# A change to a kernel

A Trainium2 kernel in raw Bass. Each change is traced through the code before it is run; then its result is given, and at the end why.

## The inputs

From the reference program:

~~~python
kernel_name = 'mk_conv_seq_d2_conv_nhwc512_17ea09'
~~~

The reference program's inputs, by name, type and shape:

~~~text
x: float32 [8, 32, 32, 512]
L0_conv_gn_scale: float32 [512]
L0_conv_gn_bias: float32 [512]
L0_conv_w_qkv: float32 [512, 1536]
L0_conv_b_qkv: float32 [1536]
L0_conv_w_out: float32 [512, 512]
L0_conv_b_out: float32 [512]
L1_conv_ln_g: float32 [512]
L1_conv_ln_b: float32 [512]
L1_conv_wq: float32 [512, 512]
L1_conv_bq: float32 [512]
L1_conv_wv: float32 [512, 512]
L1_conv_bv: float32 [512]
L1_conv_dw_w: float32 [512, 1, 7, 7]
L1_conv_dw_b: float32 [512]
L1_conv_pw_w: float32 [2, 512, 1, 1]
L1_conv_mq_w: float32 [512, 512]
L1_conv_mq_b: float32 [512]
L1_conv_mk_w: float32 [512, 512]
L1_conv_mk_b: float32 [512]
L1_conv_mv_w: float32 [512, 512]
L1_conv_mv_b: float32 [512]
L1_conv_mo_w: float32 [512, 512]
L1_conv_mo_b: float32 [512]
L1_conv_mlp_w: float32 [512, 512]
L1_conv_mlp_b: float32 [512]
~~~

## The kernel

This version passes the check below. Parts that the changes do not touch are left out, as marked.

~~~python
from contextlib import ExitStack
import concourse.bass as bass
from concourse import mybir
F32 = mybir.dt.float32
F32R = mybir.dt.float32r
ACT = mybir.ActivationFunctionType
ALU = mybir.AluOpType
AX = mybir.AxisListType.X
P = 128
B = 8
TOK = 1024
C = 512
CT = C // P
TT = TOK // P
NH = 8
HD = C // NH
HALF = TOK // 2
# ... lines 18 to 24 left out
class Region:
    def __init__(self, nc, start, end):
        self.nc, self.at, self.end = nc, start, end
    def take(self, name, shape, dt=F32):
        size = 4
        for n in shape[1:]:
            size *= n
        size = (size + 31) // 32 * 32
        assert self.at + size <= self.end, (name, self.at + size - self.end)
        t = self.nc.alloc_sbuf_tensor_at(name, shape, dt, offset=self.at)
        self.at += size
        return t
def raw(ap):
    return ap.bitcast(F32)
def own_half(h):
# ... lines 40 to 51 stand in the diff
    pool.affine_select(out=ident[:], in_=ident[:], compare_op=ALU.not_equal, fill=1.0, base=0,
                       pattern=[[-1, P]], channel_multiplier=1).then_inc(done, 1)
def layer0(nc, x, gn_scale, gn_bias, w_qkv, b_qkv, w_out, b_out, x2, n_images=B):
    NB = TOK // 256
    U = NH * TT
    QSCALE = 1.0 / HD
    with ExitStack() as ctx:
        def sem(name):
            return ctx.enter_context(nc.semaphore("a_" + name))
        ps = ctx.enter_context(nc.psum_tensor("a_ps", [P, 8, 512], F32))
        R = Region(nc, SB_START, SB_END)
        wqh = R.take("wqkv_hi", [P, CT, 3 * C], F32R)
        wql = R.take("wqkv_lo", [P, CT, 3 * C], F32R)
        woh = R.take("wout_hi", [P, CT, C], F32R)
        wol = R.take("wout_lo", [P, CT, C], F32R)
        ident = R.take("a_ident", [P, P])
        group = R.take("a_group", [P, P])
        bout = R.take("a_bout", [P, C])
# ... lines 70 to 74 left out
        neg_max = R.take("a_neg_max", [P, U])
        row_sum = R.take("a_row_sum", [P, U])
        row_inv = R.take("a_row_inv", [P, U])
        fold_t = R.take("a_fold_t", [P, 256])
        fold_r = R.take("a_fold_r", [P, 2, 256])
# ... lines 80 to 86 stand in the diff
        work = R.at
        prob = R.take("a_prob", [P, 2, TOK])
        split = R.at
        ph = R.take("a_ph", [P, 2, TT, 256], F32R)
        pl = R.take("a_pl", [P, 2, TT, 256], F32R)
# ... lines 92 to 103 stand in the diff
        W = Region(nc, work, split)
        rows = W.take("a_rows", [20, P])
        bo_raw = W.take("a_bo_raw", [P, C])
        bv_wide = W.take("a_bv_wide", [P, CT, P])
        wq_ld, wo_ld, wql_ok = [sem(f"s_wq{k}") for k in range(CT)], sem("s_wo"), sem("s_wql")
        ld, cst, spl, pe_s, chn = sem("s_ld"), sem("s_cst"), sem("s_spl"), sem("s_pe"), sem("s_chn")
        x_ld = [sem(f"x_ld{i}") for i in range(TT)]
        r_ld = [sem(f"r_ld{i}") for i in range(TT)]
        o_st = sem("o_st")
        s_ld = [sem(f"s_ld{i}") for i in range(2)]
        xt_ps, xt_sb, bn_ok, bn_ag = sem("xt_ps"), sem("xt_sb"), sem("bn_ok"), sem("bn_ag")
        st_ok, st_ps, var_ok, rstd_ok = sem("st_ok"), sem("st_ps"), sem("var_ok"), sem("rstd_ok")
        chain = sem("chain")
        xn_ok, xh_ok, xl_ok = sem("xn_ok"), sem("xh_ok"), sem("xl_ok")
        pr_ps, qk_sb, vh_ok, vl_ok = sem("pr_ps"), sem("qk_sb"), sem("vh_ok"), sem("vl_ok")
        staged, score, max_ok, exp_ok = sem("staged"), sem("score"), sem("max_ok"), sem("exp_ok")
        tr_ps, ph_ok, pl_ok, inv_ok = sem("tr_ps"), sem("ph_ok"), sem("pl_ok"), sem("inv_ok")
        av_ps, fold_cp, fold_add, att_ok = sem("av_ps"), sem("fold_cp"), sem("fold_add"), sem("att_ok")
        ah_ok, al_ok, out_ps, res_ok, out_ok = sem("ah_ok"), sem("al_ok"), sem("out_ps"), sem("res_ok"), sem("out_ok")
        cleared = [*x_ld, *r_ld, o_st, *s_ld, xt_ps, xt_sb, bn_ok, bn_ag, st_ok, st_ps, var_ok, rstd_ok, chain,
                   xn_ok, xh_ok, xl_ok, pr_ps, qk_sb, vh_ok, vl_ok, staged, score, max_ok, exp_ok, tr_ps, ph_ok,
                   pl_ok, inv_ok, av_ps, fold_cp, fold_add, att_ok, ah_ok, al_ok, out_ps, res_ok, out_ok]
        nums = [s.num for s in cleared]
        assert sorted(nums) == list(range(min(nums), max(nums) + 1))
        groups = [("qk", m, s) for m in (0, 4) for s in range(2)] + [("v", t, 0) for t in range(TT)]
        groups += [("qk", m, s) for m in (1, 5, 2, 6, 3, 7) for s in range(2)]
        qk_upto = [sum(g[0] == "qk" for g in groups[:n]) for n in range(len(groups) + 1)]
# ... lines 131 to 138 stand in the diff
                mm = pe.transpose(ps[:, t % 4, c * P:(c + 1) * P], xtok[:, t, c * P:(c + 1) * P], ident[:])
            return mm
        def keep_tile(act, t):
            return act.activation(xt[:, :, t * P:(t + 1) * P], ps[:, t % 4, :].rearrange("p (c n) -> p c n", c=CT),
                                  ACT.Copy)
        def average(pe):
            return pe.matmul(ps[:, 0, 0:8], group[:], small[:, 0:8], start=True, stop=True)
        def stats(dve, s):
            for c in range(CT):
                dve.bn_stats(bn[:, c, s, :], xt[:, c, s * HALF:(s + 1) * HALF]).then_inc(bn_ok, 1)
        def moments(dve, link):
            dve.wait_ge(bn_ok, 2 * CT)
            for c in range(CT):
                dve.bn_aggr(mv[:, c, :], bn[:, c, :, :].rearrange("p s k -> p (s k)")).then_inc(bn_ag, 1)
            dve.wait_ge(bn_ag, CT)
            link(dve.tensor_tensor(small[:, 16:20], mv[:, :, 0], mv[:, :, 0], ALU.mult))
            dve.tensor_copy(small[:, 0:4], mv[:, :, 0]).then_inc(st_ok, 1)
            dve.tensor_tensor(small[:, 4:8], small[:, 16:20], mv[:, :, 1], ALU.add).then_inc(st_ok, 1)
        def variance(dve, link):
            dve.wait_ge(st_ps, 1)
            link(dve.tensor_copy(small[:, 20:28], ps[:, 0, 0:8]))
            link(dve.tensor_tensor(small[:, 28:32], small[:, 20:24], small[:, 20:24], ALU.mult))
            link(dve.tensor_tensor(small[:, 28:32], small[:, 24:28], small[:, 28:32], ALU.subtract))
            dve.tensor_scalar(small[:, 28:32], small[:, 28:32], 0.0, 1e-6, ALU.max, ALU.add).then_inc(var_ok, 1)
        def affine(dve, link):
            dve.wait_ge(rstd_ok, 1)
            link(dve.tensor_tensor(small[:, 32:36], small[:, 32:36], vec[:, 0:4], ALU.mult))
            link(dve.tensor_tensor(small[:, 36:40], small[:, 20:24], small[:, 32:36], ALU.mult))
            link(dve.tensor_tensor(small[:, 36:40], vec[:, 4:8], small[:, 36:40], ALU.subtract))
        def normalise(dve, c):
            return dve.tensor_scalar(xt[:, c, :], xt[:, c, :], small[:, 32 + c:33 + c], small[:, 36 + c:37 + c],
                                     ALU.mult, ALU.add)
        def high(act, c):
# ... lines 172 to 180 stand in the diff
                else:
                    w, n = slice(2 * C, 3 * C), slice(m * P, (m + 1) * P)
                    pairs = ((xh[:, k, n], wqh[:, k, w]), (xh[:, k, n], wql[:, k, w]), (xl[:, k, n], wqh[:, k, w]))
# ... lines 184 to 190 stand in the diff
                for t in range(TT):
                    sp.dma_start(xtok[:, t, :], x[0, t * P:(t + 1) * P, :]).then_inc(x_ld[t], 16)
                sp.dma_start(rows[0:4, :], gn_scale.rearrange("(t p) -> t p", p=P)).then_inc(ld, 16)
                sp.dma_start(rows[4:8, :], gn_bias.rearrange("(t p) -> t p", p=P)).then_inc(ld, 16)
# ... lines 195 to 200 left out
            def _(pool):
                make_identity(pool, ident, cst)
# ... lines 203 to 215 left out
            def _(act):
                for t in range(TT):
                    act.wait_ge(xt_ps, t + 1)
                    keep_tile(act, t).then_inc(xt_sb, 1)
                for k in range(CT):
                    act.wait_ge(wq_ld[k], 16)
                    act.activation(wqh[:, k, :], wq_raw[:, k, :], ACT.Copy).then_inc(spl, 1)
                    act.wait_ge(xn_ok, k + 1)
                    high(act, k).then_inc(xh_ok, 1)
                act.wait_ge(wo_ld, 32)
                act.activation(woh[:], wo_raw[:], ACT.Copy).then_inc(spl, 1)
            @block.tensor
            def _(pe):
                pe.wait_ge(cst, 2)
                for t in range(TT):
                    pe.wait_ge(x_ld[t], 16)
                    if t >= 4:
                        pe.wait_ge(xt_sb, t - 3)
                    turn_tile(pe, t).then_inc(xt_ps, 1)
                pe.wait_ge(ld, 48)
                pe.transpose(ps[:, 4, 0:20], rows[:], ident[0:20, 0:20]).then_inc(pe_s, 1)
                pe.wait_ge(cst, 6)
                pe.wait_ge(st_ok, 2)
                average(pe).then_inc(st_ps, 1)
                pe.wait_ge(chn, 3)
                pe.wait_ge(wo_ld, 32)
                for k in range(CT):
# ... lines 243 to 252 stand in the diff
                def link(ins):
                    steps[0] += 1
                    ins.then_inc(chain, 1)
                    dve.wait_ge(chain, steps[0])
                for s in range(2):
                    dve.wait_ge(xt_sb, 4 * s + 4)
                    stats(dve, s)
                moments(dve, link)
# ... lines 261 to 264 left out
                dve.tensor_copy(bv_wide[:], vec[:, 16:20].unsqueeze(2).to_broadcast([P, CT, P])).then_inc(chn, 1)
                variance(dve, link)
                affine(dve, link)
                for c in range(CT):
                    normalise(dve, c).then_inc(xn_ok, 1)
                for k in range(CT):
# ... lines 271 to 273 left out
                    dve.wait_ge(xh_ok, k + 1)
                    low(dve, k).then_inc(xl_ok, 1)
                dve.wait_ge(spl, CT + 1)
                dve.tensor_tensor(wol[:], wo_raw[:], raw(woh[:]), ALU.subtract).then_inc(chn, 1)
                dve.wait_ge(pe_s, 2)
                dve.tensor_tensor(bout[:], ps[:, 5, :], bo_raw[:], ALU.add).then_inc(chn, 1)
        nc.all_engine_barrier(sems_to_clear=range(min(nums), max(nums) + 1))
        def image(i, after=None):
            with nc.Block() as block:
                @block.sync
                def _(sp):
                    for h in range(NH):
                        p, j = h // 2, h % 2
                        sp.wait_ge(qk_sb, 4 if p == 0 else 4 + 4 * p)
                        if h >= 2:
                            sp.wait_ge(score, TT * (h - 1))
                        for half in range(2):
                            rows_ = slice(HD * half, HD * half + HD)
                            sp.dma_start(raw(qs[rows_, j, :]), qk[own_half(h), p, :]).then_inc(s_ld[j], 16)
                            sp.dma_start(raw(kl[rows_, j, :]), qk[own_half(h), CT + p, :]).then_inc(s_ld[j], 16)
                    if after is not None:
                        for j in range(2):
# ... lines 296 to 316 stand in the diff
                                pe.wait_ge(x_ld[t], 16)
# ... lines 318 to 410 stand in the diff
                            h = b // NB
                            act.wait_ge(av_ps, b + 1)
                            if b >= 1:
                                act.wait_ge(fold_add, b)
                            act.activation(fold_t[own_half(h), :], ps[other_half(h), 6 + b % 2, 0:256], ACT.Copy)\
                                .then_inc(fold_cp, 1)
                            if b >= 2:
                                act.wait_ge(att_ok, b - 1)
                            act.activation(fold_r[own_half(h), b % 2, :], ps[own_half(h), 6 + b % 2, 256:512], ACT.Copy)\
                                .then_inc(fold_cp, 1)
                        if 2 <= i_ < U + 2:
                            u = i_ - 2
                            b = u // 2
                            for g in range(2):
                                n = 2 * u + g
                                act.wait_ge(tr_ps, n + 1)
                                if b >= 2:
                                    act.wait_ge(av_ps, b - 1)
                                act.activation(ph[:, b % 2, 4 * g:4 * g + 4, (u % 2) * P:(u % 2 + 1) * P],
                                               ps[:, 4 + n % 2, :].rearrange("p (k q) -> p k q", k=4),
                                               ACT.Copy).then_inc(ph_ok, 1)
                        if i_ < U:
                            act.wait_ge(max_ok, i_ + 1)
                            if i_ >= 2:
                                act.wait_ge(tr_ps, 2 * i_ - 2)
# ... lines 436 to 447 stand in the diff
                            keep_tile(act, t).then_inc(xt_sb, 1)
                        for c in range(CT):
                            act.wait_ge(xn_ok, c + 1)
                            high(act, c).then_inc(xh_ok, 1)
                @block.vector
                def _(dve):
                    steps = [0]
                    def link(ins):
                        steps[0] += 1
                        ins.then_inc(chain, 1)
                        dve.wait_ge(chain, steps[0])
# ... lines 459 to 465 stand in the diff
                            dve.wait_ge(score, i_ + 1)
                            dve.tensor_reduce(neg_max[:, i_:i_ + 1], ps[:, 2 * (i_ % 2):2 * (i_ % 2) + 2, :]
                                              .rearrange("p a b -> p (a b)"), AX, ALU.max, negate=True).then_inc(max_ok, 1)
                        if 6 <= i_ <= U + 4 and i_ % 2 == 0:
                            b = (i_ - 6) // 2
                            h = b // NB
                            dve.wait_ge(fold_cp, 2 * b + 2)
                            if b >= 2:
                                dve.wait_ge(att_ok, b - 1)
                            dve.tensor_tensor(fold_s[own_half(h), b % 2, :], ps[own_half(h), 6 + b % 2, 0:256],
                                              fold_t[own_half(h), :], ALU.add).then_inc(fold_add, 1)
                        if 2 <= i_ < U + 2:
                            u = i_ - 2
                            b = u // 2
                            for g in range(2):
                                n = 2 * u + g
                                here = (slice(None), b % 2, slice(4 * g, 4 * g + 4), slice((u % 2) * P, (u % 2 + 1) * P))
                                dve.wait_ge(ph_ok, n + 1)
                                dve.tensor_tensor(pl[here], ps[:, 4 + n % 2, :].rearrange("p (k q) -> p k q", k=4),
                                                  raw(ph[here]), ALU.subtract).then_inc(pl_ok, 1)
# ... lines 486 to 518 stand in the diff
                        j, n = h % 2, STAGE * h
                        hi = kh[:, j, :]
                        if 0 in parts:
                            pool.wait_ge(s_ld[j], 64 * (h // 2 + 1))
                            pool.tensor_scalar(hi, raw(qs[:, j, :]), 1.0, 0.0, ALU.mult, ALU.add).then_inc(staged, 1)
                            pool.wait_ge(staged, n + 1)
                            pool.tensor_tensor(qs[HD:P, j, :], raw(qs[HD:P, j, :]), raw(hi[HD:P, :]), ALU.subtract)\
                                .then_inc(staged, 1)
                            pool.wait_ge(staged, n + 2)
                        if 1 in parts:
                            pool.tensor_scalar(qs[0:HD, j, :], raw(hi[0:HD, :]), 1.0, 0.0, ALU.mult, ALU.add)\
                                .then_inc(staged, 1)
                            pool.wait_ge(staged, n + 3)
                            pool.tensor_scalar(hi, raw(kl[:, j, :]), 1.0, 0.0, ALU.mult, ALU.add).then_inc(staged, 1)
                            pool.wait_ge(staged, n + 4)
                        if 2 in parts:
                            pool.tensor_tensor(kl[:, j, :], raw(kl[:, j, :]), raw(hi), ALU.subtract).then_inc(staged, 1)
                            pool.wait_ge(staged, n + 5)
                    stage(0, (0, 1, 2))
                    stage(1, (0, 1, 2))
                    for b in range(U // 2):
                        h = b // NB
                        pool.wait_ge(fold_add, b + 1)
                        pool.wait_ge(fold_cp, 2 * b + 2)
                        pool.tensor_tensor(qk[own_half(h), h // 2, (b % NB) * 256:(b % NB + 1) * 256],
                                           fold_s[own_half(h), b % 2, :], fold_r[own_half(h), b % 2, :],
                                           ALU.mult).then_inc(att_ok, 1)
                        pool.wait_ge(att_ok, b + 1)
                        k, part = (b + 2) // NB, (b + 2) % NB
                        if 1 <= k <= NH - 2 and part < 3:
# ... lines 549 to 555 stand in the diff
                            pool.tensor_tensor(small[:, 32:36], small[:, 28:32], neg_half[:], ALU.pow)\
                                .then_inc(rstd_ok, 1)
                            pool.wait_ge(rstd_ok, 1)
        if n_images > 1:
# ... lines 560 to 566 left out
def layer1(nc, x2, ln_g, ln_b, wq, bq, wv, bv, dw_w, dw_b, pw_w, mq_w, mq_b, mk_w, mk_b, mv_w, mv_b,
           mo_w, mo_b, mlp_w, mlp_b, out, n_images=B):
    NK = NS
    KT = NK // P
    QG = 4
    GR = TT // QG
    U = NH * GR
    SLOTS = 4
# ... lines 575 to 586 left out
    with ExitStack() as ctx:
        def sem(name):
            return ctx.enter_context(nc.semaphore("b_" + name))
        ps = ctx.enter_context(nc.psum_tensor("b_ps", [P, 8, 512], F32))
        R = Region(nc, SB_START, SB_END)
# ... lines 592 to 594 left out
        ident = R.take("b_ident", [P, P])
# ... lines 596 to 617 left out
        row_inv = R.take("b_row_inv", [P, U * QG])
# ... lines 619 to 632 left out
        E = Region(nc, t_at, SB_END)
# ... lines 634 to 636 left out
        E = Region(nc, t_at, SB_END)
# ... lines 638 to 640 left out
        E = Region(nc, t_at, SB_END)
        xy = E.take("b_xy", [P, 2, NS])
        hx = E.take("b_hx", [P, NS])
        E = Region(nc, x_at, q_at)
# ... lines 645 to 648 left out
        E = Region(nc, l_at, t_at)
        qs = E.take("b_qs", [P, SLOTS, TOK], F32R)
        kh = E.take("b_kh", [P, SLOTS, NK], F32R)
        kl = E.take("b_kl", [P, SLOTS, NK], F32R)
        prob = E.take("b_prob", [P, 2, QG, NK])
        E = Region(nc, t_at, SB_END)
        ph = E.take("b_ph", [P, 2, KT, 512], F32R)
        pl = E.take("b_pl", [P, 2, KT, 512], F32R)
        z = Region(nc, l_at + 16384, t_at).take("b_z", [P, TT, C])
        E = Region(nc, t_at, SB_END)
# ... lines 659 to 674 left out
        o_st = [sem(f"o_st{j}") for j in range(2)]
# ... lines 676 to 698 left out
        def low(dve, t):
            return dve.tensor_tensor(xl[t // 4][:, t % 4, :], ln[t // 4][:, t % 4, :], raw(xh[t // 4][:, t % 4, :]),
                                     ALU.subtract)
# ... lines 702 to 706 left out
        def project(pe, s, c, k):
            n = slice(c * P, (c + 1) * P)
            return three(pe, ps[:, 4 * s + c, :], (xh[s][:, k, n], xl[s][:, k, n]),
                         (wh["wq"][:, k, :], wl["wq"][:, k, :]), k == 0, k == CT - 1)
        EARLY = 2
        with nc.Block() as block:
            @block.sync
            def _(sp):
# ... lines 715 to 727 left out
                for t in range(TT):
                    sp.dma_start(xs[:, t, :], x2[0, t * P:(t + 1) * P, :]).then_inc(x_ld[t], 16)
# ... lines 730 to 757 left out
            def _(act):
                act.wait_ge(w_ld["wq"], 16)
                act.activation(wh["wq"][:], raws["wq"][:], ACT.Copy).then_inc(hi_ok, 1)
                for t in range(4):
                    act.wait_ge(ln_ok, t + 1)
                    high(act, t).then_inc(xh_ok, 1)
                for g in range(12):
                    n, j = products[g // 4][0], g % 4
                    act.wait_ge(pe_s, 9 + g + 1)
                    act.activation(wh[n][:, j, :], ps[:, g % 8, :], ACT.Copy).then_inc(hi_ok, 1)
                    if g == 3:
                        act.wait_ge(w_ld["mo"], 16)
                        act.activation(wh["mo"][:], raws["mo"][:], ACT.Copy).then_inc(mo_hi, 1)
# ... lines 771 to 776 left out
            def _(pe):
# ... lines 778 to 787 left out
                pe.transpose(ps[:, 0, 0:40], rows[:], ident[0:40, 0:40]).then_inc(pe_s, 1)
# ... lines 789 to 801 left out
                pe.wait_ge(xh_ok, 4)
                pe.wait_ge(xl_ok, 4)
# ... lines 804 to 822 left out
            def _(dve):
# ... lines 824 to 829 left out
                dve.tensor_tensor(wl["wq"][:], raws["wq"][:], raw(wh["wq"][:]), ALU.subtract).then_inc(wt_sb, 1)
# ... lines 831 to 847 left out
                for t in range(4):
                    dve.wait_ge(xh_ok, t + 1)
                    low(dve, t).then_inc(xl_ok, 1)
                for g in range(12):
# ... lines 852 to 855 left out
                    if g == 3:
                        dve.wait_ge(mo_hi, 1)
                        dve.tensor_tensor(wl["mo"][:], raws["mo"][:], raw(wh["mo"][:]), ALU.subtract).then_inc(wt_sb, 1)
                        for k in range(CT):
                            dve.wait_ge(mlp_hi, k + 1)
                            dve.scalar_tensor_tensor(wl["mlp"][:, k, :], raws["mlp"][:, k, :], vec[:, 32 + k:33 + k],
                                                     raw(wh["mlp"][:, k, :]), ALU.mult, ALU.subtract).then_inc(wt_sb, 1)
# ... lines 863 to 883 left out
        def image(i, after=None):
            with nc.Block() as block:
# ... lines 886 to 930 left out
                def _(pe):
# ... lines 932 to 1002 left out
                    def output(u):
                        h = u // GR
                        if u == 0:
                            pe.wait_ge(vh_ok, KT)
                            pe.wait_ge(vl_ok, KT)
                        if u >= 2:
                            pe.wait_ge(ah_ok, u - 1)
                            pe.wait_ge(al_ok, u - 1)
                        pe.wait_ge(pl_ok, 2 * u + 2)
                        n = slice(h // 2 * P, h // 2 * P + P)
                        for kt in range(KT):
                            mm = three(pe, ps[:, 6 + u % 2, :], (vh[:, kt, n], vl[:, kt, n]),
                                       (ph[:, u % 2, kt, :], pl[:, u % 2, kt, :]), kt == 0, kt == KT - 1)
                        mm.then_inc(av_ps, 1)
                    def scores(u):
                        h, g = u // GR, u % GR
                        j = h % SLOTS
                        if g == 0:
                            pe.wait_ge(s_ld[j], 96 * (h // SLOTS + 1))
                        if u >= 2:
                            pe.wait_ge(exp_ok, QG * (u - 1))
                        for t in range(QG):
                            dst = ps[:, 2 * (u % 2) + t // 2, (t % 2) * NK:(t % 2 + 1) * NK]
                            q_ = qs[:, j, (QG * g + t) * P:(QG * g + t + 1) * P]
                            pe.matmul(dst, q_, kh[:, j, :], start=True, stop=False)
                            mm = pe.matmul(dst, q_, kl[:, j, :], start=False, stop=True)
                        mm.then_inc(score, 1)
                    def transposes(u):
                        pe.wait_ge(sc_ok, QG * (u + 1))
                        for kt in range(KT):
                            if u >= 1:
                                pe.wait_ge(pl_ok, 2 * u - 1 + kt)
                            for t in range(QG):
                                mm = pe.transpose(ps[:, 4 + kt, t * P:(t + 1) * P],
                                                  prob[:, u % 2, t, kt * P:(kt + 1) * P], ident[:])
                            mm.then_inc(tr_ps, 1)
# ... lines 1039 to 1085 left out
                def _(act):
# ... lines 1087 to 1138 left out
                    def output(u):
                        h, g = u // GR, u % GR
                        act.wait_ge(av_ps, u + 1)
                        act.activation(qh[own_half(h), h // 2, g * 512:(g + 1) * 512],
                                       ps[own_half(h), 6 + u % 2, :], ACT.Copy).then_inc(ah_ok, 1)
                    def transposes(u):
                        for kt in range(KT):
                            n = KT * u + kt
                            act.wait_ge(tr_ps, n + 1)
                            if u >= 2:
                                act.wait_ge(av_ps, u - 1)
                            act.activation(ph[:, u % 2, kt, :], ps[:, 4 + kt, :], ACT.Copy).then_inc(ph_ok, 1)
# ... lines 1151 to 1185 left out
                def _(dve):
                    steps = [0]
                    def link(ins):
# ... lines 1189 to 1275 left out
                    def output(u):
                        h, g = u // GR, u % GR
                        here = (own_half(h), h // 2, slice(g * 512, (g + 1) * 512))
                        dve.wait_ge(ah_ok, u + 1)
                        dve.tensor_tensor(ql[here], ps[own_half(h), 6 + u % 2, :], raw(qh[here]), ALU.subtract)\
                           .then_inc(al_ok, 1)
# ... lines 1282 to 1290 left out
                    def transposes(u):
                        for kt in range(KT):
                            dve.wait_ge(ph_ok, KT * u + kt + 1)
                            dve.tensor_tensor(pl[:, u % 2, kt, :], ps[:, 4 + kt, :], raw(ph[:, u % 2, kt, :]),
                                              ALU.subtract).then_inc(pl_ok, 1)
# ... lines 1296 to 1353 left out
                def _(pool):
# ... lines 1355 to 1363 left out
                    def residual(t):
                        pool.wait_ge(z_ld[t], 16)
                        pool.tensor_tensor(z[:, t, :], z[:, t, :], bmo[:], ALU.add).then_inc(z_ok, 1)
                        pool.wait_ge(z_ok, t + 1)
# ... lines 1368 to 1397 left out
def build(nc, a, out, n_images=B):
    x2 = nc.dram_tensor("x2", [B, TOK, C], F32, kind="Internal").ap()
# ... lines 1400 to 1420 left out
~~~

## The check

Each version is built for the chip and then run in the instruction-level simulator with its race detector on. The run must end, and the outputs must be finite and agree with the reference within bounds. A version can fail by a data race, a semaphore race, a deadlock, NaN or inf, wrong values, a read of memory that it has not written, or a refusal by the build. The simulator fills memory that was never written with NaN and refuses most reads of bytes that still belong to an earlier tile.

## Change 1, to the kernel above

~~~diff
--- before.py
+++ after.py
@@ -40,12 +40,8 @@
     return slice(HD * (h % 2), HD * (h % 2) + HD)
 def other_half(h):
     return slice(HD * (1 - h % 2), HD * (1 - h % 2) + HD)
-def v_hi(tile):
-    return tile.rearrange("p (q f d) -> p q f d", q=NH // 2, f=4)[:, :, 0:4:3, :]
-def v_lo(tile):
-    return tile.rearrange("p (q f d) -> p q f d", q=NH // 2, f=4)[:, :, 1:3, :]
 def by_head(ap):
-    return ap.rearrange("p (q e d) -> p q e d", q=NH // 2, e=2)
+    return ap.rearrange("p (h d) -> p h d", h=NH)
 def make_identity(pool, ident, done):
     pool.memset(ident[:], 0.0).then_inc(done, 1)
     pool.wait_ge(done, 1)
@@ -80,7 +76,7 @@
         fold_s = R.take("a_fold_s", [P, 2, 256])
         qk = R.take("a_qk", [P, 2 * CT, TOK])
         v_at = R.at
-        v = R.take("a_v", [P, TT, NH * P], F32R)
+        v = R.take("a_v", [P, NH, TT, P], F32R)
         qs = R.take("a_qs", [P, 2, TOK], F32R)
         kh = R.take("a_kh", [P, 2, TOK], F32R)
         kl = R.take("a_kl", [P, 2, TOK], F32R)
@@ -92,12 +88,15 @@
         S = Region(nc, split, SB_END)
         xh = S.take("a_xh", [P, CT, TOK], F32R)
         xl = S.take("a_xl", [P, CT, TOK], F32R)
-        S = Region(nc, v_at, v_at + 32768)
-        ah = S.take("a_ah", [P, CT, TOK], F32R)
-        al = S.take("a_al", [P, CT, TOK], F32R)
+        a2 = Region(nc, v_at, v_at + 28672).take("a_a2", [P, 2 * CT - 1, TOK], F32R)
+        al_last = Region(nc, work - 8192, work - 4096).take("a_al_last", [P, TOK], F32R)
+        ah = [a2[:, 2 * c, :] for c in range(CT)]
+        al = [a2[:, 2 * c + 1, :] for c in range(CT - 1)] + [al_last]
         xtok = Region(nc, v_at - 16384, v_at).take("a_xtok", [P, TT, C])
         xt = Region(nc, work - 16384 - 8192, SB_END).take("a_xt", [P, CT, TOK])
-        tok = Region(nc, work - 8192, work + 8192).take("a_tok", [P, TT, C])
+        tok_a = Region(nc, work - 4096, work + 8192).take("a_tok_a", [P, 6, C])
+        tok_b = Region(nc, v_at + 28672, v_at + 32768).take("a_tok_b", [P, 2, C])
+        tok = [tok_a[:, t, :] for t in range(6)] + [tok_b[:, t, :] for t in range(2)]
         W = Region(nc, v_at, v_at + 32768)
         wq_raw = W.take("a_wq_raw", [P, CT, 3 * C])
         wo_raw = W.take("a_wo_raw", [P, CT, C])
@@ -131,8 +130,11 @@
         v_upto = [sum(g[0] == "v" for g in groups[:n]) for n in range(len(groups) + 1)]
         n_qk, n_v = qk_upto[-1], v_upto[-1]
         STAGE = 5
-        AVERAGE_AT = 2
+        AVERAGE_AT = 3
         POWER_AT = 3
+        SPLIT_AT = {16 * c + 23 + 2 * s: (c, slice(s * HALF, (s + 1) * HALF)) for c in range(CT - 1) for s in range(2)}
+        SPLIT_AT.update({U + 2 * j: (CT - 1, slice(256 * j, 256 * j + 256)) for j in range(NB)})
+        SPLITS = 2 * (CT - 1)
         mv = small[:, 8:16].rearrange("p (c m) -> p c m", m=2)
         def turn_tile(pe, t):
             for c in range(CT):
@@ -172,9 +174,9 @@
             return act.activation(xh[:, c, :], xt[:, c, :], ACT.Copy)
         def low(dve, c):
             return dve.tensor_tensor(xl[:, c, :], xt[:, c, :], raw(xh[:, c, :]), ALU.subtract)
-        def project(pe, g):
+        def project(pe, g, chunks=range(CT)):
             kind, m, s = groups[g]
-            for k in range(CT):
+            for k in chunks:
                 if kind == "qk":
                     w, n = slice(m * P, (m + 1) * P), slice(s * HALF, (s + 1) * HALF)
                     pairs = ((wqh[:, k, w], xh[:, k, n]), (wqh[:, k, w], xl[:, k, n]), (wql[:, k, w], xh[:, k, n]))
@@ -184,7 +186,14 @@
                 for e, (a, b) in enumerate(pairs):
                     mm = pe.matmul(ps[:, g % 8, :], a, b, start=k == 0 and e == 0, stop=k == CT - 1 and e == 2)
             return mm
-        EARLY = 2
+        EARLY = 4
+        LATE = 2
+        def early(pe):
+            for k in range(CT):
+                pe.wait_ge(xh_ok, k + 1)
+                pe.wait_ge(xl_ok, k + 1)
+                for g in range(EARLY):
+                    project(pe, g, (k,))
         with nc.Block() as block:
             @block.sync
             def _(sp):
@@ -243,10 +252,7 @@
                     mm = pe.matmul(ps[:, 5, :], bv_wide[:, k, :], wo_raw[:, k, :], start=k == 0, stop=k == CT - 1)
                 mm.then_inc(pe_s, 1)
                 pe.wait_ge(wql_ok, CT)
-                pe.wait_ge(xh_ok, CT)
-                pe.wait_ge(xl_ok, CT)
-                for g in range(EARLY):
-                    project(pe, g)
+                early(pe)
             @block.vector
             def _(dve):
                 steps = [0]
@@ -296,21 +302,26 @@
                             sp.wait_ge(s_ld[j], 64 * (NH // 2))
                         for t in range(TT):
                             sp.dma_start(xtok[:, t, :], after[i, t * P:(t + 1) * P, :]).then_inc(x_ld[t], 16)
-                    sp.wait_ge(tr_ps, 2 * U)
+                    sp.wait_ge(score, U)
                     for t in range(TT):
-                        sp.dma_start(tok[:, t, :], x[i, t * P:(t + 1) * P, :]).then_inc(r_ld[t], 16)
+                        if t == 2:
+                            sp.wait_ge(tr_ps, 2 * U)
+                        if t == 6:
+                            sp.wait_ge(av_ps, U // 2)
+                        sp.dma_start(tok[t], x[i, t * P:(t + 1) * P, :]).then_inc(r_ld[t], 16)
                     for t in range(TT):
                         sp.wait_ge(out_ok, t + 1)
-                        sp.dma_start(x2[i, t * P:(t + 1) * P, :], tok[:, t, :]).then_inc(o_st, 16)
+                        sp.dma_start(x2[i, t * P:(t + 1) * P, :], tok[t]).then_inc(o_st, 16)
                     sp.wait_ge(o_st, 16 * TT)
                 @block.tensor
                 def _(pe):
-                    for g in range(EARLY, len(groups)):
-                        if g >= 8:
-                            pe.wait_ge(qk_sb, qk_upto[g - 7])
-                            if v_upto[g - 7]:
-                                pe.wait_ge(vl_ok, v_upto[g - 7])
-                        project(pe, g).then_inc(pr_ps, 1)
+                    def projections(numbers):
+                        for g in numbers:
+                            if g >= 8:
+                                pe.wait_ge(qk_sb, qk_upto[g - 7])
+                                if v_upto[g - 7]:
+                                    pe.wait_ge(vl_ok, v_upto[g - 7])
+                            project(pe, g).then_inc(pr_ps, 1)
                     def turn(tiles):
                         if after is not None:
                             for t in tiles:
@@ -318,93 +329,118 @@
                                 if t >= 4:
                                     pe.wait_ge(xt_sb, t - 3)
                                 turn_tile(pe, t).then_inc(xt_ps, 1)
-                    pe.wait_ge(qk_sb, n_qk)
-                    pe.wait_ge(vl_ok, n_v)
-                    for i_ in range(U + 7):
-                        if i_ >= 5:
-                            b, part = (i_ - 5) // 2, (i_ - 5) % 2
-                            if b < U // 2:
-                                h = b // NB
-                                if part == 0:
-                                    pe.wait_ge(inv_ok, b + 1)
-                                    if b >= 2:
-                                        pe.wait_ge(fold_add, b - 1)
-                                        pe.wait_ge(fold_cp, 2 * b - 2)
-                                    for n in range(2):
-                                        u = 2 * b + n
-                                        pe.transpose(ps[:, 6 + b % 2, 256 + n * P:256 + (n + 1) * P],
-                                                     row_inv[:, u:u + 1].to_broadcast([P, P]), ident[:])
-                                pe.wait_ge(pl_ok, 4 * b + 3 + part)
-                                for kt in range(4 * part, 4 * part + 4):
-                                    for e, q_ in enumerate((ph, pl)):
-                                        mm = pe.matmul(ps[:, 6 + b % 2, 0:256], v[:, kt, h * P:(h + 1) * P], q_[:, b % 2, kt, :],
-                                                       start=kt == 0 and e == 0, stop=kt == TT - 1 and e == 1)
-                                if part == 1:
-                                    mm.then_inc(av_ps, 1)
-                        if i_ < U:
-                            h, t = i_ // TT, i_ % TT
-                            j = h % 2
-                            if t == 0:
-                                pe.wait_ge(staged, STAGE * (h + 1))
-                            if i_ >= 2:
-                                pe.wait_ge(exp_ok, i_ - 1)
-                            for kb in range(2):
-                                bank = ps[:, 2 * (i_ % 2) + kb, :]
-                                q_ = qs[:, j, t * P:(t + 1) * P]
-                                n = slice(kb * 512, (kb + 1) * 512)
-                                pe.matmul(bank, q_, kh[:, j, n], start=True, stop=False)
-                                mm = pe.matmul(bank, q_, kl[:, j, n], start=False, stop=True)
-                            mm.then_inc(score, 1)
-                        if 2 <= i_ < U + 2:
-                            u = i_ - 2
-                            pe.wait_ge(exp_ok, u + 1)
-                            for g in range(2):
-                                n = 2 * u + g
-                                if n >= 2:
-                                    pe.wait_ge(pl_ok, n - 1)
-                                for kk in range(4):
-                                    kt = 4 * g + kk
-                                    mm = pe.transpose(ps[:, 4 + n % 2, kk * P:(kk + 1) * P],
-                                                      prob[:, u % 2, kt * P:(kt + 1) * P], ident[:])
-                                mm.then_inc(tr_ps, 1)
-                        if i_ == U + 2:
-                            turn(range(4))
-                    for t in range(TT):
-                        if t >= 4:
+                    def scores(i_):
+                        h, t = i_ // TT, i_ % TT
+                        j = h % 2
+                        if t == 0:
+                            pe.wait_ge(staged, STAGE * (h + 1))
+                        if i_ < 2:
+                            pe.wait_ge(qk_sb, qk_upto[len(groups) - 8 + 2 * i_ + 2])
+                        else:
+                            pe.wait_ge(exp_ok, i_ - 1)
+                        for kb in range(2):
+                            bank = ps[:, 2 * (i_ % 2) + kb, :]
+                            q_ = qs[:, j, t * P:(t + 1) * P]
+                            n = slice(kb * 512, (kb + 1) * 512)
+                            pe.matmul(bank, q_, kh[:, j, n], start=True, stop=False)
+                            mm = pe.matmul(bank, q_, kl[:, j, n], start=False, stop=True)
+                        mm.then_inc(score, 1)
+                    def transposes(u):
+                        pe.wait_ge(exp_ok, u + 1)
+                        if u == 0:
+                            pe.wait_ge(qk_sb, n_qk)
+                        for g in range(2):
+                            n = 2 * u + g
+                            if n >= 2:
+                                pe.wait_ge(pl_ok, n - 1)
+                            for kk in range(4):
+                                kt = 4 * g + kk
+                                mm = pe.transpose(ps[:, 4 + n % 2, kk * P:(kk + 1) * P],
+                                                  prob[:, u % 2, kt * P:(kt + 1) * P], ident[:])
+                            mm.then_inc(tr_ps, 1)
+                    def output(b, part):
+                        h = b // NB
+                        if part == 0:
+                            pe.wait_ge(inv_ok, b + 1)
+                            if b == 0:
+                                pe.wait_ge(vl_ok, n_v)
+                            if b >= 2:
+                                pe.wait_ge(fold_add, b - 1)
+                                pe.wait_ge(fold_cp, 2 * b - 2)
+                            for n in range(2):
+                                u = 2 * b + n
+                                pe.transpose(ps[:, 6 + b % 2, 256 + n * P:256 + (n + 1) * P],
+                                             row_inv[:, u:u + 1].to_broadcast([P, P]), ident[:])
+                        pe.wait_ge(pl_ok, 4 * b + 3 + part)
+                        for kt in range(4 * part, 4 * part + 4):
+                            for e, q_ in enumerate((ph, pl)):
+                                mm = pe.matmul(ps[:, 6 + b % 2, 0:256], v[:, h, kt, :], q_[:, b % 2, kt, :],
+                                               start=kt == 0 and e == 0, stop=kt == TT - 1 and e == 1)
+                        if part == 1:
+                            mm.then_inc(av_ps, 1)
+                    def out_tile(t):
+                        if t == 0:
+                            pe.wait_ge(pl_ok, 2 * U - 1)
+                        elif t == 1:
+                            pe.wait_ge(pl_ok, 2 * U)
+                        elif t in (2, 3):
+                            pe.wait_ge(fold_add, U // 2 + t - 3)
+                            pe.wait_ge(fold_cp, U + 2 * (t - 3))
+                        else:
                             pe.wait_ge(out_ok, t - 3)
                         n = slice(t * P, (t + 1) * P)
                         for k in range(CT):
-                            if t in (0, TT // 2):
-                                pe.wait_ge(ah_ok, CT * (t // 4) + k + 1)
-                                pe.wait_ge(al_ok, CT * (t // 4) + k + 1)
-                            for e, (a, b) in enumerate(((ah[:, k, n], woh[:, k, :]), (ah[:, k, n], wol[:, k, :]),
-                                                        (al[:, k, n], woh[:, k, :]))):
+                            if k == 0 and t == 0:
+                                pe.wait_ge(ah_ok, SPLITS)
+                                pe.wait_ge(al_ok, SPLITS)
+                            if k == CT - 1 and t % 2 == 0:
+                                pe.wait_ge(ah_ok, SPLITS + t // 2 + 1)
+                                pe.wait_ge(al_ok, SPLITS + t // 2 + 1)
+                            for e, (a, b) in enumerate(((ah[k][:, n], woh[:, k, :]), (ah[k][:, n], wol[:, k, :]),
+                                                        (al[k][:, n], woh[:, k, :]))):
                                 mm = pe.matmul(ps[:, 4 + t % 4, :], a, b, start=k == 0 and e == 0,
                                                stop=k == CT - 1 and e == 2)
                         mm.then_inc(out_ps, 1)
-                        if t == 0:
-                            turn(range(4, TT))
+                    projections(range(EARLY, len(groups) - LATE))
+                    scores(0)
+                    scores(1)
+                    projections(range(len(groups) - LATE, len(groups)))
+                    for i_ in range(2, U + 5):
+                        if i_ >= 5:
+                            output((i_ - 5) // 2, (i_ - 5) % 2)
+                        if i_ < U:
+                            scores(i_)
+                        if i_ < U + 2:
+                            transposes(i_ - 2)
+                        if i_ in (U + 1, U + 2):
+                            turn(range(2 * (i_ - U - 1), 2 * (i_ - U)))
+                        if i_ == U + 3:
+                            out_tile(0)
+                    out_tile(1)
+                    turn(range(4, TT))
+                    for t in range(2, TT):
+                        out_tile(t)
                         if after is not None and t == AVERAGE_AT:
                             pe.wait_ge(st_ok, 2)
                             average(pe).then_inc(st_ps, 1)
                     if after is not None:
-                        pe.wait_ge(xh_ok, CT)
-                        pe.wait_ge(xl_ok, CT)
-                        for g in range(EARLY):
-                            project(pe, g)
+                        early(pe)
                 @block.scalar
                 def _(act):
-                    for g, (kind, m, s) in enumerate(groups):
+                    def evict(g):
+                        kind, m, s = groups[g]
                         if g >= EARLY:
                             act.wait_ge(pr_ps, g + 1 - EARLY)
                         if kind == "v":
-                            act.activation(v_hi(v[:, m, :]), by_head(ps[:, g % 8, :]), ACT.Copy).then_inc(vh_ok, 1)
+                            act.activation(v[:, :, m, 0:HD], by_head(ps[:, g % 8, :]), ACT.Copy).then_inc(vh_ok, 1)
                         elif m < CT:
                             act.activation(qk[:, m, s * HALF:(s + 1) * HALF], ps[:, g % 8, :], ACT.Identity,
                                            bias=bq[:, m:m + 1], scale=QSCALE).then_inc(qk_sb, 1)
                         else:
                             act.activation(qk[:, m, s * HALF:(s + 1) * HALF], ps[:, g % 8, :], ACT.Identity,
                                            bias=vec[:, 8 + m:9 + m]).then_inc(qk_sb, 1)
+                    for g in range(len(groups) - LATE):
+                        evict(g)
                     for i_ in range(U + 7):
                         if 6 <= i_ <= U + 4 and i_ % 2 == 0:
                             b = (i_ - 6) // 2
@@ -436,12 +472,12 @@
                             act.activation(prob[:, i_ % 2, :], ps[:, 2 * (i_ % 2):2 * (i_ % 2) + 2, :]
                                            .rearrange("p a b -> p (a b)"), ACT.Exp,
                                            bias=neg_max[:, i_:i_ + 1], accum_out=row_sum[:, i_:i_ + 1]).then_inc(exp_ok, 1)
-                    act.wait_ge(av_ps, U // 2)
-                    for s in range(2):
-                        n = slice(s * HALF, (s + 1) * HALF)
-                        for c in range(CT):
-                            act.wait_ge(att_ok, 2 * NB * (c + 1))
-                            act.activation(ah[:, c, n], qk[:, c, n], ACT.Copy).then_inc(ah_ok, 1)
+                            if i_ < LATE:
+                                evict(len(groups) - LATE + i_)
+                        if i_ in SPLIT_AT:
+                            c, n = SPLIT_AT[i_]
+                            act.wait_ge(att_ok, 2 * NB * (c + 1) if c < CT - 1 else U // 2 - NB + (i_ - U) // 2 + 1)
+                            act.activation(ah[c][:, n], qk[:, c, n], ACT.Copy).then_inc(ah_ok, 1)
                     if after is not None:
                         for t in range(TT):
                             act.wait_ge(xt_ps, t + 1)
@@ -459,7 +495,7 @@
                     for g, (kind, m, s) in enumerate(groups):
                         if kind == "v":
                             dve.wait_ge(vh_ok, m + 1)
-                            dve.tensor_tensor(v_lo(v[:, m, :]), by_head(ps[:, g % 8, :]), raw(v_hi(v[:, m, :])),
+                            dve.tensor_tensor(v[:, :, m, HD:P], by_head(ps[:, g % 8, :]), raw(v[:, :, m, 0:HD]),
                                               ALU.subtract).then_inc(vl_ok, 1)
                     for i_ in range(U + 7):
                         if i_ < U:
@@ -486,33 +522,45 @@
                             if u % 2 == 1:
                                 dve.wait_ge(exp_ok, u + 1)
                                 dve.reciprocal(row_inv[:, u - 1:u + 1], row_sum[:, u - 1:u + 1]).then_inc(inv_ok, 1)
-                    for s in range(2):
-                        n = slice(s * HALF, (s + 1) * HALF)
-                        for c in range(CT):
-                            dve.wait_ge(ah_ok, CT * s + c + 1)
-                            dve.tensor_tensor(al[:, c, n], qk[:, c, n], raw(ah[:, c, n]), ALU.subtract)\
+                        if i_ in SPLIT_AT:
+                            c, n = SPLIT_AT[i_]
+                            dve.wait_ge(ah_ok, list(SPLIT_AT).index(i_) + 1)
+                            dve.tensor_tensor(al[c][:, n], qk[:, c, n], raw(ah[c][:, n]), ALU.subtract)\
                                .then_inc(al_ok, 1)
-                    for t in range(TT):
-                        if after is not None:
-                            if t == 0:
-                                for s in range(2):
-                                    dve.wait_ge(xt_sb, 4 * s + 4)
-                                    stats(dve, s)
-                                moments(dve, link)
-                            if t == 1:
-                                variance(dve, link)
-                            if t == 2:
-                                affine(dve, link)
-                            if t in (2, 3):
-                                for c in (2 * t - 4, 2 * t - 3):
-                                    normalise(dve, c).then_inc(xn_ok, 1)
-                            if t >= 4:
-                                c = t - 4
-                                dve.wait_ge(xh_ok, c + 1)
-                                low(dve, c).then_inc(xl_ok, 1)
+                    def residual(t):
                         dve.wait_ge(out_ps, t + 1)
                         dve.wait_ge(res_ok, t + 1)
-                        dve.tensor_tensor(tok[:, t, :], ps[:, 4 + t % 4, :], tok[:, t, :], ALU.add).then_inc(out_ok, 1)
+                        dve.tensor_tensor(tok[t], ps[:, 4 + t % 4, :], tok[t], ALU.add).then_inc(out_ok, 1)
+                    def split(c):
+                        dve.wait_ge(xh_ok, c + 1)
+                        low(dve, c).then_inc(xl_ok, 1)
+                    if after is None:
+                        for t in range(TT):
+                            residual(t)
+                    else:
+                        dve.wait_ge(xt_sb, 4)
+                        stats(dve, 0)
+                        residual(0)
+                        dve.wait_ge(xt_sb, 8)
+                        stats(dve, 1)
+                        moments(dve, link)
+                        residual(1)
+                        residual(2)
+                        variance(dve, link)
+                        affine(dve, link)
+                        normalise(dve, 0).then_inc(xn_ok, 1)
+                        normalise(dve, 1).then_inc(xn_ok, 1)
+                        split(0)
+                        residual(3)
+                        normalise(dve, 2).then_inc(xn_ok, 1)
+                        split(1)
+                        residual(4)
+                        normalise(dve, 3).then_inc(xn_ok, 1)
+                        split(2)
+                        residual(5)
+                        split(3)
+                        residual(6)
+                        residual(7)
                 @block.gpsimd
                 def _(pool):
                     def stage(h, parts):
@@ -549,7 +597,7 @@
                             stage(k + 1, (part,))
                     for t in range(TT):
                         pool.wait_ge(r_ld[t], 16)
-                        pool.tensor_tensor(tok[:, t, :], tok[:, t, :], bout[:], ALU.add).then_inc(res_ok, 1)
+                        pool.tensor_tensor(tok[t], tok[t], bout[:], ALU.add).then_inc(res_ok, 1)
                         if after is not None and t == POWER_AT:
                             pool.wait_ge(res_ok, t + 1)
                             pool.wait_ge(var_ok, 1)
~~~

### Trace

1. Inventory, in diff order.
 - Helpers: `v_hi`/`v_lo` go; `by_head` becomes `p (h d) -> p h d`.
 - `v`: `[P, TT, NH*P]` becomes `[P, NH, TT, P]`.
 - Overlays: `a2` (7 rows on `v`), `al_last`, `tok_a`, `tok_b`; `ah`, `al` and `tok` become lists.
 - Constants: `AVERAGE_AT` 3, `SPLIT_AT`, `SPLITS`, `EARLY` 4, `LATE` 2; `project` takes `chunks`; `early(pe)` runs k-outer into banks 0-3.
 - Setup: PE calls `early`.
 - SP: residual loads gated by `score`, `tr_ps`, `av_ps`.
 - PE: closures, late projections after two scores, `out_tile` waits, `turn` placement.
 - ACT, DVE: `evict`, in-loop splits, rescheduled tail. Pool: `tok[t]`.

2. Does the new V layout alter the result? The old interleave gave an odd head lo in columns 0-63 and hi in 64-127; the new one gives every head hi in `0:HD` and lo in `HD:P`. The output therefore has hi rows 0-63 and lo rows 64-127. The fold copies `ps[other_half(h)...]` into `fold_t[own_half(h)]` and adds `ps[own_half(h)...]`, so the sum is hi+lo either way. Shapes: `v[:, :, m, 0:HD]` is [128, 8, 64], as is `by_head(ps[...])`. The stationary operand `v[:, h, kt, :]` is [128,128] and contiguous. The arithmetic is preserved.

3. Bytes. `v` is 8·8·128·4 = 32768, so head h occupies `v_at+4096h`. `a2` is 7·4096 = 28672: `ah[c]` is on head 2c, `al[c]` on head 2c+1, `ah[3]` on head 6. `tok_b` is 2·512·4 = 4096, on head 7. `kl` is the last take before `work`, 8192 bytes: `al_last` covers `kl[:,0]`, and `tok_a` (12288) covers `kl[:,1]` and all of `prob`, ending at `split`. `xt` covers `qs` and `kh`, ending at `work-8192`. The new views are disjoint from each other and from `xt`; each take fits its region exactly.

4. Can a split overwrite V still being read? `SPLIT_AT` keys are 23, 25, 39, 41, 55, 57, then 64, 66, 68, 70. At 23 ACT waits `att_ok` 8, meaning blocks 0-7, heads 0 and 1; `att_ok` follows `fold_add`, which follows `av_ps`, so PE has finished V heads 0 and 1. `ah[0]` overlays head 0; DVE's `al[0]` overlays head 1 behind `ah_ok`. At 39 the value is 16, at 55 it is 24. At 64+2j it is 28+j+1: head 6 is complete at 28, and block 28+j supplies the second half of columns 256j. `al_last` overlays head 6's `kl` slot, whose last scores are at i_=55, while DVE has already seen `score` 64. Every split is covered.

5. Do those in-loop waits lock? `att_ok` 8 needs block 7, whose folds run on ACT and DVE at i_=20, before 23. Block 15 folds at 36, block 23 at 52, block 28 at 62, block 31 at 68; the matching splits are at 39, 55, 64, 70. Pool's intermediate `stage(7,(0,))` after block 22 needs only `score` 48. The loop bound U+7=71 includes 70. DVE's `list(SPLIT_AT).index(i_) + 1` runs 1 to 10 in ACT's order. No cycle appears.

6. Late projections. Of the 24 groups, 22 and 23 go to banks 6 and 7. `scores(0)` writes banks 0,1, last held by groups 16,17, and waits `qk_upto[18]` = 10; `scores(1)` waits `qk_upto[20]` = 12 for groups 18,19. `projections` 22 waits `qk_upto[15]` and `v_upto[15]`=8, freeing bank 6. `transposes(0)` waits `n_qk`, which frees banks 4-7; `output(0,0)` waits `vl_ok` 8. ACT runs `exp(0)`, `evict(22)`, `exp(1)`, `evict(23)`; PE issues groups 22 and 23 after both scores without waiting on an exp. `staged` 5 needs only `qk_sb` 4. This is live.

7. `ph` overlays `xh`: can ACT write `ph` while groups 22/23 still read `xh`? The first `ph` write is at i_=2, after `evict(23)` waited `pr_ps` 20, which is all 20 counted groups. `pl` follows `ph_ok`. `prob`, written sooner, lies below `split`. Closed by that wait.

8. PE tail. Its loop ends at i_=68, giving `output(31,1)`. `turn(0,1)` at 65 writes banks 0,1 after `transposes(63)` waited `exp_ok` 64; `turn(2,3)` follows at 66. `out_tile(0)` at 67 uses bank 4 and waits `pl_ok` 127, including n=126, the last even one. Tile 1 waits 128. Tile 2 (bank 6) waits `fold_add` 31 and `fold_cp` 62, covering b=30; tile 3 waits 32 and 64. From tile 4, `out_ok` t-3 frees the bank. For k=3, even t waits 7, 8, 9, 10, each chunk serving two tiles. The block-31 accumulation open across 67/68 is in bank 7, so bank 4's start flag, which by the Trainium skill's PSUM page clears only its own bank, leaves it alone.

9. Does `out_tile(0)` block what it waits for? `ah_ok` 7 comes from ACT at 64, which needs `att_ok` 29, hence `output(28,1)` at PE i_=62. ACT's `av_ps` 30 at 64 is also earlier. It can proceed.

10. Residual loads. `tok[0:2]` overlays `kl[:,1]`: `score` 64 marks the final score matmul. Tokens 2-5 overlay `prob`: `tr_ps` 128. Tokens 6,7 overlay V head 7: `av_ps` 32. Loads of `xtok` still sit behind `s_ld` 256 on both slots. The final `o_st` wait protects the next image.

11. DVE tail by hand. `stats(0)` at `xt_sb` 4, `residual(0)` at `out_ps` 1, `stats(1)` at 8; PE's `turn(4..7)` comes before tile 2 and needs only the `x_ld` loads and ACT's `xt_sb`. `residual(1)` and `residual(2)` need tiles 1 and 2. `variance` needs `st_ps`: PE issues `average` after tile 3, which needs no `out_ok`. `average` overwrites bank 0 after `st_ok` 2, hence after `xt_sb` 8. Pool gives `rstd_ok` after `res_ok` 4 and `var_ok`; residuals 0-2 need only `res_ok` 3. Each `split(c)` follows `normalise(c)`, and ACT's `high` is issued in c order. Tiles 4-7 need `out_ok` 1-4, given by residuals 0-3 in order. This terminates, with all eight residuals and four splits present.

12. ACT lost its explicit `av_ps` U//2 wait. `high` writes `xh` over `ph`; but at i_=68 ACT waits `av_ps` 32 for b=31, so the guard remains. `xl` over `pl` follows `xh_ok`.

13. `early`: each k waits `xh_ok` and `xl_ok` k+1. The start flag is only at k=0, e=0 and each group has its own bank, so interleaving four groups is legal. Banks 0-3 were emptied by `xt_sb` 8 and `variance`, both before `xl_ok` 1; residuals 4-7 read banks 4-7. In setup `wql_ok` CT still precedes, and `high(k)` follows the `wqh` k copy on ACT. `evict` skips `pr_ps` for g<4 and subtracts `EARLY` beyond.

14. Names: `split(c)` shadows the outer `split` only inside the DVE function. `al_last` is a handle indexed `[:, n]`, the others are slices; both accept it. Whether left-out layer1 lines use the removed helpers cannot be seen; printed ones do not.

15. Weighing: no fault was found. The riskiest new access is `tok_b` and `a2` over live `v`, closed by `sp.wait_ge(av_ps, U // 2)` and the `att_ok` waits; next is `ph` over `xh`, closed by `evict(23)`. The forecast is that the version passes.

Verdict before the run: it passes the check (chance of passing: 90 in 100).

### Result

The version passed the check. It also gave the right result on a Trainium2 chip.

## Why change 1 passed

A near version failed with a data race:

~~~text
RaceCondition: Single-core race (core 0)
WRITE(a_a2_77) without proper synchronization with prior op READ(a_v_68) which is PE instruction #1630, but this WRITE is only synchronized with PE instructions through #1626.
Prior Instruction I-2518 :  PE Matmult out=[dt.float32@a_ps_set+3072:[[4096, 128], [1, 256]]] in=[dt.float32r@a_pl_74_set:[[4096, 128], [1, 256]], dt.float32r@a_v_68_set+7168:[[8192, 128], [1, 128]]] start_tensor_calc=False stop_tensor_calc=False tile_size=(128, 128) tile_position=(0, 0) 
[cut]
~~~

From that version to this one (the hunks that bear on the fault; 3 others are left out):

~~~diff
--- before.py
+++ after.py
@@ -89,9 +89,13 @@
         xh = S.take("a_xh", [P, CT, TOK], F32R)
         xl = S.take("a_xl", [P, CT, TOK], F32R)
-        a2 = Region(nc, v_at, v_at + 32768).take("a_a2", [P, CT, 2, TOK], F32R)
-        ah, al = a2[:, :, 0, :], a2[:, :, 1, :]
+        a2 = Region(nc, v_at, v_at + 28672).take("a_a2", [P, 2 * CT - 1, TOK], F32R)
+        al_last = Region(nc, work - 8192, work - 4096).take("a_al_last", [P, TOK], F32R)
+        ah = [a2[:, 2 * c, :] for c in range(CT)]
+        al = [a2[:, 2 * c + 1, :] for c in range(CT - 1)] + [al_last]
         xtok = Region(nc, v_at - 16384, v_at).take("a_xtok", [P, TT, C])
         xt = Region(nc, work - 16384 - 8192, SB_END).take("a_xt", [P, CT, TOK])
-        tok = Region(nc, work - 8192, work + 8192).take("a_tok", [P, TT, C])
+        tok_a = Region(nc, work - 4096, work + 8192).take("a_tok_a", [P, 6, C])
+        tok_b = Region(nc, v_at + 28672, v_at + 32768).take("a_tok_b", [P, 2, C])
+        tok = [tok_a[:, t, :] for t in range(6)] + [tok_b[:, t, :] for t in range(2)]
         W = Region(nc, v_at, v_at + 32768)
         wq_raw = W.take("a_wq_raw", [P, CT, 3 * C])
@@ -301,10 +305,12 @@
                     sp.wait_ge(score, U)
                     for t in range(TT):
-                        if t == TT // 2:
+                        if t == 2:
                             sp.wait_ge(tr_ps, 2 * U)
-                        sp.dma_start(tok[:, t, :], x[i, t * P:(t + 1) * P, :]).then_inc(r_ld[t], 16)
+                        if t == 6:
+                            sp.wait_ge(av_ps, U // 2)
+                        sp.dma_start(tok[t], x[i, t * P:(t + 1) * P, :]).then_inc(r_ld[t], 16)
                     for t in range(TT):
                         sp.wait_ge(out_ok, t + 1)
-                        sp.dma_start(x2[i, t * P:(t + 1) * P, :], tok[:, t, :]).then_inc(o_st, 16)
+                        sp.dma_start(x2[i, t * P:(t + 1) * P, :], tok[t]).then_inc(o_st, 16)
                     sp.wait_ge(o_st, 16 * TT)
                 @block.tensor
@@ -520,10 +526,10 @@
                             c, n = SPLIT_AT[i_]
                             dve.wait_ge(ah_ok, list(SPLIT_AT).index(i_) + 1)
-                            dve.tensor_tensor(al[:, c, n], qk[:, c, n], raw(ah[:, c, n]), ALU.subtract)\
+                            dve.tensor_tensor(al[c][:, n], qk[:, c, n], raw(ah[c][:, n]), ALU.subtract)\
                                .then_inc(al_ok, 1)
                     def residual(t):
                         dve.wait_ge(out_ps, t + 1)
                         dve.wait_ge(res_ok, t + 1)
-                        dve.tensor_tensor(tok[:, t, :], ps[:, 4 + t % 4, :], tok[:, t, :], ALU.add).then_inc(out_ok, 1)
+                        dve.tensor_tensor(tok[t], ps[:, 4 + t % 4, :], tok[t], ALU.add).then_inc(out_ok, 1)
                     def split(c):
                         dve.wait_ge(xh_ok, c + 1)
~~~

The easiest place to break is the split of the last channel group. It starts at i_=64, while head 7's V is still in use. Its wait `U // 2 - NB + (i_ - U) // 2 + 1` gives `att_ok` 29 to 32, so by that wait the first chunk knows only that blocks 0-28 are finished; the fold's `av_ps` 30, waited for earlier at i_=64, adds block 29. Blocks 30 and 31 still need all of head 7.

The near version put `al` for c=3 in `a2[:, :, 1, :]`, on bytes 28672-32767 of `v`, which is head 7. Its message names a write to `a_a2` against a PE read of `a_v` at +7168. As an element offset, 7168 is 7·1024: head 7, kt 0. The output at +3072 is 6·512, bank 6, so an even block. The writer is cut from the message; likely it is the DVE write at j=0, columns 0:256 (kt 0 and 1), against block 30, since block 28 is already ordered.

Here `a2` has seven rows, and the last low part goes to `al_last` on `kl[:,0]`, whose last reader is head 6's scores. Head 7's bytes go to `tok_b`, loaded only after `sp.wait_ge(av_ps, U // 2)`. Row 6, for `ah[3]`, lies on head 6 and needs blocks 24-27 finished, which `att_ok` 29 gives. The rule, that nothing may overwrite bytes without proper synchronization with their reader, comes from the message.

The trace in hindsight. Step 4 decided it: it matched every split with the head it overwrites, and placed `al_last` on a `kl` slot idle since i_=55. Step 10 closed the other half, with head 7's bytes reloaded only at `av_ps` 32. Recounted: the split waits 8, 16, 24 and 29-32, the `pl_ok` waits 127 and 128, and the `fold_add`/`fold_cp` waits 31/62 and 32/64 all hold. Step 14 left open whether unprinted layer1 lines use the removed helpers; the passing run settles that the build accepts the version. The result was also right on the chip, which is reported separately from the simulator pass.

To carry over. When split results are written over a buffer by head while the attention loop still runs, check for each chunk which head's bytes it covers and whether its wait counts every block of that head, the last head above all.
